# A change to a kernel

A Trainium2 kernel in raw Bass. Each change is traced through the code before it is run; then its result is given, and at the end why.

## The inputs

From the reference program:

~~~python
kernel_name = 'mk_early_fusion_d2_tok_img768_r4_3024fa'
~~~

The reference program's inputs, by name, type and shape:

~~~text
x: float32 [16, 3, 128, 128]
txt: float32 [16, 32, 192]
L0_tok_ln_weight: float32 [3840]
L0_tok_ln_bias: float32 [3840]
L0_tok_proj_weight: float32 [192, 3840]
L0_tok_proj_bias: float32 [192]
L0_attn_W_reduce: float32 [192, 96]
L0_attn_b_reduce: float32 [96]
L0_attn_W_qkv: float32 [96, 288]
L0_attn_b_qkv: float32 [288]
L0_attn_W_proj: float32 [96, 192]
L0_attn_b_proj: float32 [192]
L0_ffn_w_router: float32 [192, 8]
L0_ffn_wi: float32 [8, 192, 768]
L0_ffn_wo: float32 [8, 768, 192]
L1_attn_w_qkv: float32 [576, 192]
L1_attn_w_proj: float32 [192, 192]
L1_attn_b_proj: float32 [192]
L1_ffn_slot_params: float32 [192, 8, 4]
L1_ffn_scale: float32 []
L1_ffn_W_down: float32 [8, 192, 24]
L1_ffn_b_down: float32 [8, 24]
L1_ffn_W_up: float32 [8, 24, 192]
L1_ffn_b_up: float32 [8, 192]
~~~

## The kernel

This version passes the check below. Parts that the changes do not touch are left out, as marked.

~~~python
from contextlib import ExitStack
import concourse.bass as bass
from concourse import mybir
ALU = mybir.AluOpType
ACT = mybir.ActivationFunctionType
F32 = mybir.dt.float32
AX_X = mybir.AxisListType.X
B, C, IMG, PATCH = 16, 3, 128, 16
SIDE = IMG // PATCH
IMG_TOK = SIDE * SIDE
TXT_TOK = 32
N = IMG_TOK + TXT_TOK
D = 192
HD = D // 2
PAIRS = B // 2
PATCH_DIM = PATCH * PATCH * 5 * C
K_IN = C * PATCH * PATCH
K_HALO = C * 4 * PATCH
KT_IN = K_IN // 128
KT = KT_IN + 2
HALO2 = K_HALO - 128
W_TILES = 5 * KT_IN + 1
C1, HEADS0, HDIM0, SEGS = 96, 12, 8, 4
SEG = N // SEGS
GRP = 4
NGRP = HEADS0 // GRP
PADSEG = 32
SCALE0 = float(HDIM0) ** -0.5
E, F = 8, 768
S = 2 * N
CAP = int(2 * 1.25 * S / E)
PADCAP = 64
FT = F // 128
SLOTS = PAIRS * CAP
NS, PS_, HS = 8, 4, 24
NP = NS * PS_
LN_EPS = 1e-5
L1_EPS = 1e-12
L2_EPS = 1e-6
TINY = 1e-18
CONSTS = [("ident", 128), ("ones", 128), ("tri", 96), ("l1mask", 96), ("iota", CAP), ("vmask", 32),
# ... lines 42 to 46 left out
CONST_W = _at
def build(nc, xin, xhalo, txt, wtok, wtok2, lnw, lnb, tokbias, consts, wred, bred, wqkv0, bqkv0, wproj0, bproj0,
          wrouter, wi, wo, wq1, wkv1, wproj1, bproj1, slots, lscale, wdown, bdown, wup, bup, out):
    with ExitStack() as ctx:
        def sb(name, shape, dt=F32):
            return ctx.enter_context(nc.sbuf_tensor("sb_" + name, shape, dt))
        sems = {}
        def sem(name):
            if name not in sems:
                sems[name] = ctx.enter_context(nc.semaphore(name))
            return sems[name]
        PS = ctx.enter_context(nc.psum_tensor("banks", [128, 8, 512], F32))
        cst = sb("cst", [128, CONST_W])
        def const(name, rows=128):
            a, w = CONST_AT[name]
            return cst[0:rows, a:a + w]
# ... lines 63 to 71 left out
        x_k = shared2[:, 0:nx].rearrange("k (q t n) -> k q t n", q=2, t=KT)
        x_sq = shared2[:, nx:2 * nx].rearrange("k (q t n) -> k q t n", q=2, t=KT)
        w_eff = shared2[:, 2 * nx:2 * nx + KT * (D + 1)].rearrange("k (t n) -> k t n", t=KT)
        tok_bias = sb("tok_bias", [128, D])
# ... lines 76 to 87 left out
        mv = sb("mv", [N, 4, 2])
        rs_tmp = sb("rs_tmp", [128, 8, 4])
        rs = sb("rs", [128, 4])
        xn = sb("xn", [N, 4, D])
# ... lines 92 to 116 left out
        comb = shared3[:, 0:4 * E * PADCAP].rearrange("t (q p e c) -> t q p e c", q=2, p=2, e=E)
        xeT = shared2[0:HD].rearrange("k (a e g c) -> k a e g c", a=2, e=E, g=PAIRS)
        wi_sl = sb("wi_sl", [HD, 2, 2, F])
        wo_sl = sb("wo_sl", [128, 2, FT, D])
        hidT = shared4[:].rearrange("f (q t s) -> f q t s", q=2, t=FT)
        e_out = shared[:].rearrange("s (g e) d -> s g e d", g=PAIRS)
        combT = sb("combT", [128, 2, 2, E // 2, N])
        w_q1 = sb("w_q1", [HD, 2, D])
# ... lines 125 to 145 left out
        cmb = sb("cmb", [N, 2, 4, NP])
        c_st = sb("c_st", [N, 3, 4])
        cmbT = sb("cmbT", [128, 4, N])
        dspT = sb("dspT", [128, 2, N])
        d_st = sb("d_st", [128, 3])
        dsp = sb("dsp", [N, 4 * NP])
        x_tT = shared3[:, 0:2 * B * NP].rearrange("k (a s) -> k a s", a=2)
        hidS = shared4[0:HD, 4608:4608 + 2 * B * NP].rearrange("k (a s) -> k a s", a=2)
        y_t = shared2[:, 0:4 * D].rearrange("s (j d) -> s j d", j=4)
        Y_BANK = (4, 5, 6, 0)
        DONE = ((0, 3), (3, 4))
        ident = const("ident")
        ones = const("ones")
        def stand(eng):
            eng.sem_inc(sem("carried_" + ("ve" if eng is nc.vector else "pe")), 1)
        def flip(dst, src):
            rows = src.shape[0]
            return nc.tensor.transpose(dst, src, ident[0:rows, 0:rows])
        block = ctx.enter_context(nc.Block())
        @block.sync
        def _(sp):
            sp.dma_start(cst[:], consts).then_inc(sem("cst_in"), 16)
            sp.dma_start(ln_w[:], lnw).then_inc(sem("lnwb_in"), 16)
            sp.dma_start(ln_b[:], lnb).then_inc(sem("lnwb_in"), 16)
            sp.dma_start(tok_bias[:], tokbias.partition_broadcast(128)).then_inc(sem("tokbias_in"), 16)
            for c in range(3):
                a, b = c * 10, (c + 1) * 10 + (c == 2)
                sp.dma_start(w_tok[:, a:b], wtok[:, a:b]).then_inc(sem(f"wtok_in{c}"), 16)
            sp.dma_start(w_tok2[:], wtok2).then_inc(sem("wtok2_in"), 16)
            sp.dma_start(h[IMG_TOK:N], txt.rearrange("b t d -> t b d")).then_inc(sem("txt_in"), 16)
            for q in range(2):
                sp.dma_start(x_k[:, q, 0:KT - 1], xin[q]).then_inc(sem(f"x_in{q}"), 16)
                sp.dma_start(x_k[0:HALO2, q, KT - 1], xhalo[q]).then_inc(sem(f"x_in{q}"), 16)
            with sp.Fori(1, PAIRS // 2) as i:
                for q in range(2):
                    sp.wait_ge(sem("tok_ps"), i * 2 + (q - 1))
                    sp.dma_start(x_k[:, q, 0:KT - 1], xin[bass.ds(i * 2 + q, 1)]).then_inc(sem(f"x_in{q}"), 16)
                    sp.dma_start(x_k[0:HALO2, q, KT - 1], xhalo[bass.ds(i * 2 + q, 1)]).then_inc(sem(f"x_in{q}"), 16)
            n = 0
            for dst, src in [(w_red[:], wred), (b_red[:], bred), (w_qkv0[:], wqkv0), (b_qkv0[:], bqkv0),
                             (w_proj0[:], wproj0), (b_proj0[:], bproj0.partition_broadcast(N)),
                             (w_router[:], wrouter)]:
                sp.dma_start(dst, src).then_inc(sem("attn0_in"), 16)
            for dst, src in [(w_q1[:], wq1), (w_kv1[:], wkv1), (w_proj1[:], wproj1),
                             (b_proj1[:], bproj1.partition_broadcast(N)), (slot_raw[:], slots),
                             (l_scale[:], lscale.partition_broadcast(HD)), (w_down[:], wdown), (b_down[:], bdown),
                             (w_up[:], wup), (b_up[:], bup)]:
                sp.dma_start(dst, src).then_inc(sem("layer1_in"), 16)
            with sp.Fori(0, E // 2) as i:
                for q in range(2):
                    sp.wait_ge(sem("eo_ps"), i * 4 + 2 * q + 2)
                    sp.dma_start(wi_sl[:, q], wi[bass.ds(i * 2 + q, 1)]).then_inc(sem(f"wexp_in{q}"), 16)
                    sp.dma_start(wo_sl[:, q], wo[bass.ds(i * 2 + q, 1)]).then_inc(sem(f"wexp_in{q}"), 16)
            out_v = out.rearrange("b t d -> t b d")
            for b in range(0, B, 4):
                sp.wait_ge(sem("y_added"), b + 4)
                sp.dma_start(out_v[:, b:b + 4], h[:, b:b + 4]).then_inc(sem("stored"), 16)
            sp.wait_ge(sem("stored"), 16 * (B // 4))
        @block.gpsimd
        def _(gp):
            gp.wait_ge(sem("cst_in"), 16)
            gp.tensor_copy(w_eff[:, :, D], const("mult")).then_inc(sem("mult_ready"), 1)
            gp.memset(qT[:], 0.0).then_inc(sem("pads_zero"), 1)
            gp.memset(h_all[:, 0:4], 0.0).then_inc(sem("pads_zero"), 1)
            gp.memset(h_all[:, B + 4:B + 8], 0.0).then_inc(sem("pads_zero"), 1)
            gp.wait_ge(sem("w_eff"), KT)
            gp.wait_ge(sem("bias_row_ps"), 1)
            gp.memset(shared[:], 0.0).then_inc(sem("pads_zero"), 1)
            gp.wait_ge(sem("attn0_in"), 16 * 7)
            def keep_normalized(i):
                gp.wait_ge(sem("r_xn"), i * 4 + 4)
                gp.tensor_copy(xn2_all[:, bass.ds(i * 4, 4), :], xnr[:]).then_inc(sem("r_kept"), 1)
            with gp.Fori(0, B // 4) as i:
                gp.wait_ge(sem("a_xn"), i * 4 + 4)
                for p in range(4):
                    hp = h_all[:, bass.ds(i * 4 + (4 + p), 1), :]
                    gp.tensor_tensor(hp, hp, b_proj0[:].unsqueeze(1), ALU.add).then_inc(sem("h_biased"), 1)
                keep_normalized(i)
            keep_normalized(B // 4)
            with gp.Fori(0, PAIRS // 2) as i:
                for q in range(2):
                    gp.wait_ge(sem("disp_ps"), i * 4 + 2 * q + 2)
                    if q == 0:
                        gp.wait_ge(sem("r_kept"), B // 4 + 1)
                    gp.tensor_copy(x_disp[:, q], xn2[:, bass.ds(i * 4 + 2 * q, 2), :]).then_inc(sem("xdisp"), 1)
            gp.wait_ge(sem("layer1_in"), 16 * 10)
            gp.wait_ge(sem("xeT"), 2 * PAIRS + 4)
            gp.memset(shared3[:], 0.0).then_inc(sem("pads_zero"), 1)
            with gp.Fori(0, B // 4) as i:
                gp.wait_ge(sem("b_xn"), i * 4 + 4)
                for p in range(4):
                    hp = h[:, bass.ds(i * 4 + p, 1), :]
                    gp.tensor_tensor(hp, hp, b_proj1[:].unsqueeze(1), ALU.add).then_inc(sem("h_biased"), 1)
        @block.tensor
        def _(pe):
            pe.sem_inc(sem("disp_ps"), 4)
            pe.sem_inc(sem("eo_ps"), 4)
            pe.sem_inc(sem("b_h"), 2)
            pe.wait_ge(sem("lnwb_in"), 32)
            for t in range(W_TILES):
                if t % 10 == 0 and t < 30:
                    pe.wait_ge(sem(f"wtok_in{t // 10}"), 16)
                nc.tensor.matmul(PS[:, 0, 0:D], ln_b[:, t:t + 1].to_broadcast([128, 128]), w_tok[:, t],
                                 start=(t == 0), stop=False)
            pe.wait_ge(sem("wtok2_in"), 16)
            nc.tensor.matmul(PS[:, 0, 0:D], ln_b[0:HALO2, W_TILES:W_TILES + 1].to_broadcast([HALO2, 128]), w_tok2[:],
                             start=False, stop=True).then_inc(sem("bias_row_ps"), 1)
            pe.wait_ge(sem("w_eff"), KT)
            for t in range(KT):
                rows = 128 if t < KT - 1 else HALO2
                mm = nc.tensor.matmul(PS[:, 1, 0:D], ones[0:rows], w_eff[0:rows, t, 0:D], start=(t == 0), stop=(t == KT - 1))
            mm.then_inc(sem("col_sum_ps"), 1)
            pe.wait_ge(sem("mult_ready"), 1)
            with pe.Fori(0, PAIRS // 2) as i:
                for q in range(2):
                    pe.wait_ge(sem(f"x_in{q}"), i * 32 + 32)
                    pe.wait_ge(sem("tok_mid"), i * 2 + q + 1)
# ... lines 263 to 271 left out
                    mm.then_inc(sem("tok_ps"), 1)
            pe.wait_ge(sem("attn0_in"), 16 * 7)
            pe.wait_ge(sem("pads_zero"), 4)
            def route_products(i):
# ... lines 276 to 284 left out
                for q in range(2):
                    pe.wait_ge(sem("r_xnT"), i * 2 + q + 1)
                    for p in range(2):
                        for kh in range(2):
                            mm = nc.tensor.matmul(PS[0:N, 4 * q + 3, 4 * N + p * E:4 * N + (p + 1) * E],
                                                  xnT[:, q, kh, p * N:(p + 1) * N], w_router[:, kh],
                                                  start=(kh == 0), stop=(kh == 1))
                    mm.then_inc(sem("r_logit_ps"), 1)
            with pe.Fori(0, B // 4) as i:
                for q in range(2):
                    pe.wait_ge(sem("a_xn"), i * 4 + 2 * q + 2)
                    for p in range(2):
                        for kh in range(2):
                            mm = flip(PS[0:HD, 4 * q, (kh * 2 + p) * N:(kh * 2 + p + 1) * N],
                                      xn[:, 2 * q + p, kh * HD:(kh + 1) * HD])
                    mm.then_inc(sem("a_xnT_ps"), 1)
                for q in range(2):
# ... lines 302 to 377 left out
            with pe.Fori(0, PAIRS // 2) as i:
                for q in range(2):
# ... lines 380 to 382 left out
                    for dh in range(2):
# ... lines 384 to 387 left out
                        mm.then_inc(sem("disp_ps"), 1)
            pe.wait_ge(sem("xeT"), 2 * PAIRS + 4)
            with pe.Fori(0, E // 2) as i:
                for q in range(2):
# ... lines 392 to 413 left out
            def turn_comb(i):
                for q in range(2):
                    for p in range(2):
                        pe.wait_ge(sem("comb"), i * 4 + 2 * q + p + 1)
                        for ep in range(E // 2):
                            mm = flip(PS[:, 4 * q + p, ep * N:(ep + 1) * N],
                                      comb[:, q, p, 2 * ep:2 * ep + 2].rearrange("t e c -> t (e c)"))
                        mm.then_inc(sem("combT_ps"), 1)
            def combine(i):
                for q in range(2):
                    for p in range(2):
                        pe.wait_ge(sem("combT"), i * 4 + 2 * q + p + 1)
                        for ep in range(E // 2):
                            mm = nc.tensor.matmul(PS[0:N, 4 * q + 2, p * D:(p + 1) * D], combT[:, q, p, ep],
                                                  e_out[:, bass.ds(i * 2 + q, 1), ep].rearrange("s g d -> s (g d)"),
                                                  start=(ep == 0), stop=(ep == E // 2 - 1))
                    mm.then_inc(sem("moe_ps"), 1)
# ... lines 431 to 483 left out
            LAST = B // 4 - 1
# ... lines 485 to 537 left out
            def soft_hidden(j):
                pe.wait_ge(sem("s_xtT"), j + 1)
                for mh in range(2):
                    for kh in range(2):
                        mm = nc.tensor.matmul(PS[0:HD, (1, 7)[mh], j * 128:(j + 1) * 128], w_down[:, kh, mh * HD:(mh + 1) * HD],
                                              x_tT[:, kh, j * 128:(j + 1) * 128], start=(kh == 0), stop=(kh == 1))
                mm.then_inc(sem("s_hid_ps"), 1)
            def slot_outputs(j):
                if j >= 2:
                    pe.wait_ge(sem("s_yt"), j - 1)
                for mh in range(2):
                    mm = nc.tensor.matmul(PS[:, 2 + j % 2, 0:D], hidS[:, mh, j * 128:(j + 1) * 128], w_up[:, mh],
                                          start=(mh == 0), stop=(mh == 1))
                mm.then_inc(sem("s_yt_ps"), 1)
            def token_outputs(b):
                j, p = b // 4, b % 4
                pe.wait_ge(sem("s_yt"), j + 1)
                if b >= 4:
                    pe.wait_ge(sem("y_added"), b - 3)
                rows = slice(p * NP, (p + 1) * NP)
                nc.tensor.matmul(PS[0:N, Y_BANK[b % 4], 0:D], cmbT[rows, j], y_t[rows, j], start=True,
                                 stop=True).then_inc(sem("s_y_ps"), 1)
# ... lines 560 to 577 left out
        def _(act):
            def rsqrt_seed(var, tmp, dst, eps, done):
                nc.scalar.activation(tmp, var, ACT.Ln, bias=eps).then_inc(sem("act_ln"), 1)
                act.wait_ge(sem("act_ln"), done)
                return nc.scalar.activation(dst, tmp, ACT.Exp, scale=-0.5)
            act.sem_inc(sem("xeT"), 4)
            act.sem_inc(sem("hidT"), 2)
            eps = eps_col[:, 0:1]
            act.preload_act_table_set("natural_log_exp_and_others")
            act.wait_ge(sem("eps_ready"), 2)
            with act.Fori(0, PAIRS // 2) as i:
                for q in range(2):
                    act.wait_ge(sem(f"x_in{q}"), i * 32 + 32)
                    nc.scalar.activation(x_sq[:, q, 0:KT - 1], x_k[:, q, 0:KT - 1], ACT.Square)
                    nc.scalar.activation(x_sq[0:HALO2, q, KT - 1], x_k[0:HALO2, q, KT - 1], ACT.Square).then_inc(sem("x_sq"), 1)
                    act.wait_ge(sem("tok_var"), i * 2 + q + 1)
                    rsqrt_seed(tok_stat[:, 3:4], tok_stat[:, 4:5], tok_stat[:, 5:6], eps,
                               i * 2 + q + 1).then_inc(sem("tok_seed"), 1)
            LN0 = PAIRS
            act.wait_ge(sem("attn0_in"), 16 * 7)
            act.wait_ge(sem("pads_zero"), 4)
            def norm_seed(i):
                act.wait_ge(sem("a_mv"), i * 4 + 4)
                rsqrt_seed(mv[:, :, 1], rs_tmp[0:N, 0], rs_tmp[0:N, 1], eps[0:N],
                           i * 2 + LN0 + 1).then_inc(sem("a_seed"), 1)
            def route_seed(i):
                act.wait_ge(sem("r_mv"), i * 4 + 4)
                rsqrt_seed(mv[:, :, 1], rs_tmp[0:N, 0], rs_tmp[0:N, 1], eps[0:N],
                           i * 2 + LN0 + 2).then_inc(sem("r_seed"), 1)
            def route_drain(i):
                for q in range(2):
                    act.wait_ge(sem("r_xnT_ps"), i * 2 + q + 1)
                    nc.scalar.copy(xnT[:, q].rearrange("k a t -> k (a t)"), PS[0:HD, 4 * q + 3, 0:4 * N]
                                   ).then_inc(sem("r_xnT"), 1)
                for q in range(2):
                    act.wait_ge(sem("r_logit_ps"), i * 2 + q + 1)
                    nc.scalar.copy(logits_all[:, bass.ds(i * 4 + 2 * q, 2), :],
                                   PS[0:N, 4 * q + 3, 4 * N:4 * N + 2 * E].rearrange("t (p e) -> t p e", p=2)
                                   ).then_inc(sem("r_logit"), 1)
            norm_seed(0)
            with act.Fori(0, B // 4) as i:
                for q in range(2):
                    act.wait_ge(sem("a_xnT_ps"), i * 2 + q + 1)
                    nc.scalar.copy(xnT[:, q].rearrange("k a t -> k (a t)"), PS[0:HD, 4 * q, 0:4 * N]).then_inc(sem("a_xnT"), 1)
                for q in range(2):
                    act.wait_ge(sem("a_xr_ps"), i * 2 + q + 1)
                    nc.scalar.activation(xrT[:, q], PS[0:C1, 4 * q + 1, 0:2 * N], ACT.Identity, bias=b_red[:]
                                         ).then_inc(sem("a_xrT"), 1)
                for q in range(2):
                    nc.scalar.activation(xr_rep[:, q], PS[0:C1, 4 * q + 1, 0:2 * N].rearrange("c (a t) -> c a t", t=SEG)
                                         .unsqueeze(2).to_broadcast([C1, 2 * SEGS, GRP, SEG]), ACT.Identity, bias=b_red[:]
                                         ).then_inc(sem("a_xrT"), 1)
                route_seed(i)
                for q in range(2):
                    act.wait_ge(sem("a_kexp"), i * 2 + q + 1)
                    nc.scalar.activation(qT[:, q, :, :, 0:SEG],
                                         PS[0:C1, 4 * q, 0:2 * N].rearrange("c (p s t) -> c p s t", p=2, s=SEGS),
                                         ACT.Identity, bias=b_qkv0[:, 0:1]).then_inc(sem("a_qT"), 1)
                for q in range(2):
                    act.wait_ge(sem("a_sub"), i * 2 + q + 1)
                    nc.scalar.activation(prob[:, q], prob[:, q], ACT.Exp, scale=SCALE0).then_inc(sem("a_exp"), 1)
                route_drain(i)
                norm_seed(i + 1)
                for q in range(2):
                    for p in range(2):
# ... lines 643 to 645 left out
                for q in range(2):
                    act.wait_ge(sem("a_oT_ps"), i * 2 + q + 1)
                    nc.scalar.activation(oT[:, q], PS[0:C1, 4 * q + 1, 0:2 * N], ACT.Identity, bias=b_qkv0[:, 2:3]
                                         ).then_inc(sem("a_oT"), 1)
            route_seed(B // 4)
# ... lines 651 to 653 left out
            nc.scalar.activation(r_e[:, 1], r_e[:, 0], ACT.Exp).then_inc(sem("r_exp"), 1)
            with act.Fori(0, PAIRS // 2) as i:
                for q in range(2):
                    for dh in range(2):
# ... lines 658 to 661 left out
            act.wait_ge(sem("slot_ss"), 1)
            rsqrt_seed(slot_s[:, 0], slot_s[:, 1], slot_s[:, 2], 0.0, LN1).then_inc(sem("slot_seed"), 1)
            with act.Fori(0, E // 2) as i:
                for q in range(2):
# ... lines 666 to 670 left out
            def drain_comb(i):
                for q in range(2):
                    for p in range(2):
                        act.wait_ge(sem("combT_ps"), i * 4 + 2 * q + p + 1)
                        nc.scalar.copy(combT[:, q, p].rearrange("s e t -> s (e t)"), PS[:, 4 * q + p, 0:E // 2 * N]
                                       ).then_inc(sem("combT"), 1)
            def linear_seed(i):
                act.wait_ge(sem("b_mv"), i * 4 + 4)
                rsqrt_seed(mv[:, :, 1], rs_tmp[0:N, 0], rs_tmp[0:N, 1], eps[0:N], i + LN1 + 1).then_inc(sem("b_seed"), 1)
            def drain_inputs(i):
                for q in range(2):
                    act.wait_ge(sem("b_xnT_ps"), i * 2 + q + 1)
                    nc.scalar.copy(xnT[:, q].rearrange("k a t -> k (a t)"), PS[0:HD, 4 * q + 3, 0:4 * N]
                                   ).then_inc(sem("b_xnT"), 1)
            def drain_keys(i):
                for q in range(2):
                    for p in range(2):
                        act.wait_ge(sem("b_kv"), i * 4 + 2 * q + p + 1)
                        nc.scalar.activation(abs_k[:, q, p], PS[0:N, 4 * q + p, 0:D], ACT.Abs).then_inc(sem("b_absk"), 1)
                    act.wait_ge(sem("b_q_ps"), i * 2 + q + 1)
                    nc.scalar.copy(q1T[:, q].rearrange("k a t -> k (a t)"), PS[0:HD, 4 * q + 2, 0:4 * N]).then_inc(sem("b_q1T"), 1)
            def drain_outputs(i):
                for q in range(2):
                    act.wait_ge(sem("b_oT_ps"), i * 2 + q + 1)
                    nc.scalar.copy(o1T[:, q].rearrange("k p a t -> k (p a t)"), PS[0:HD, 4 * q, 0:4 * N]
                                   ).then_inc(sem("b_o1T"), 1)
            def soft_seed(j):
                act.wait_ge(sem("s_var"), 2 * j + 2)
                rsqrt_seed(soft_st[:, 0:2], soft_st[:, 2:4], soft_st[:, 4:6], 0.0, LN2 + j + 1).then_inc(sem("s_seed"), 1)
            def soft_drain(j):
                act.wait_ge(sem("s_dsp_ps"), j + 1)
                if j > 0:
                    act.wait_ge(sem("s_xt_ps"), j)
                nc.scalar.copy(dsp[:], PS[0:N, 5, 0:128]).then_inc(sem("s_dsp"), 1)
                act.wait_ge(sem("s_cmbT_ps"), j + 1)
                nc.scalar.copy(cmbT[:, j], PS[:, 6, 0:N]).then_inc(sem("s_cmbT"), 1)
            def soft_drain_inputs(j):
                act.wait_ge(sem("s_xt_ps"), j + 1)
                nc.scalar.copy(x_tT[:, :, j * 128:(j + 1) * 128], PS[0:HD, 5, 128:384].rearrange("k (a s) -> k a s", a=2)
                               ).then_inc(sem("s_xtT"), 1)
            LAST = B // 4 - 1
# ... lines 712 to 742 left out
            def soft_gelu(part):
                a, b = DONE[part]
                act.wait_ge(sem("s_hid_ps"), b)
                for mh in range(2):
                    nc.scalar.activation(hidS[:, mh, a * 128:b * 128], PS[0:HD, (1, 7)[mh], a * 128:b * 128], ACT.Gelu,
                                         bias=b_down[:, mh:mh + 1]).then_inc(sem("s_gelu"), 1)
# ... lines 749 to 753 left out
        def _(ve):
            def refine(var, eps, seed, t, dst, base, per, i, k):
                def tick(ins, j):
                    ins.then_inc(sem("dve_newton"), 1)
                    ve.wait_ge(sem("dve_newton"), i * (4 * per) + (base + 4 * k + j))
                tick(ve.scalar_tensor_tensor(t[0], var, eps, seed, ALU.add, ALU.mult), 1)
                tick(ve.tensor_tensor(t[1], t[0], seed, ALU.mult), 2)
                tick(ve.tensor_scalar(t[2], t[1], -0.5, 1.5, ALU.mult, ALU.add), 3)
                tick(ve.tensor_tensor(dst, t[2], seed, ALU.mult), 4)
            ve.sem_inc(sem("e_out"), 4)
            ve.memset(eps_col[:, 0:1], LN_EPS).then_inc(sem("eps_ready"), 1)
            ve.memset(eps_col[:, 1:2], 0.0).then_inc(sem("eps_ready"), 1)
            ve.wait_ge(sem("lnwb_in"), 32)
            ve.wait_ge(sem("wtok_in0"), 16)
            n = 0
            for t in range(KT - 1):
                shifts = range(5 * t, 5 * t + 5) if t < KT_IN else range(5 * t, 5 * t + 1)
                for k in shifts:
                    if k in (10, 20):
                        ve.wait_ge(sem(f"wtok_in{k // 10}"), 16)
                    dst = w_eff[:, t, 0:D]
                    if k == shifts[0]:
                        ins = ve.tensor_scalar(dst, w_tok[:, k], ln_w[:, k:k + 1], None, ALU.mult)
                    else:
                        ve.wait_ge(sem("fold"), n)
                        ins = ve.scalar_tensor_tensor(dst, w_tok[:, k], ln_w[:, k:k + 1], dst, ALU.mult, ALU.add)
                    if k == shifts[-1]:
                        ins.then_inc(sem("w_eff"), 1)
                    else:
                        ins.then_inc(sem("fold"), 1)
                        n += 1
            ve.wait_ge(sem("wtok2_in"), 16)
            ve.tensor_scalar(w_eff[0:HALO2, KT - 1, 0:D], w_tok2[:], ln_w[0:HALO2, W_TILES:W_TILES + 1], None,
                             ALU.mult).then_inc(sem("w_eff"), 1)
            ve.wait_ge(sem("bias_row_ps"), 1)
            ve.wait_ge(sem("tokbias_in"), 16)
            ve.tensor_tensor(bias_row[:], PS[:, 0, 0:D], tok_bias[:], ALU.add).then_inc(sem("bias_row"), 1)
            ve.wait_ge(sem("col_sum_ps"), 1)
            ve.tensor_copy(col_sum[:], PS[:, 1, 0:D]).then_inc(sem("bias_row"), 1)
            ve.wait_ge(sem("bias_row"), 2)
            ve.sem_inc(sem("tok_mid"), 2)
            st = tok_stat
            with ve.Fori(0, PAIRS // 2) as i:
                for q in range(2):
                    ps = PS[:, 2 + q]
                    ve.wait_ge(sem("tok_ps"), i * 2 + q + 1)
                    ve.tensor_scalar(st[:, 0:1], ps[:, D:D + 1], -1.0 / PATCH_DIM, None, ALU.mult).then_inc(sem("tok_m"), 1)
                    ve.tensor_scalar(st[:, 1:2], ps[:, 200:201], 1.0 / PATCH_DIM, None, ALU.mult).then_inc(sem("tok_m"), 1)
                    ve.wait_ge(sem("tok_m"), i * 6 + q * 3 + 2)
                    ve.tensor_tensor(st[:, 2:3], st[:, 0:1], st[:, 0:1], ALU.mult).then_inc(sem("tok_m"), 1)
                    ve.wait_ge(sem("tok_m"), i * 6 + q * 3 + 3)
                    ve.tensor_tensor(st[:, 3:4], st[:, 1:2], st[:, 2:3], ALU.subtract).then_inc(sem("tok_var"), 1)
                    ve.scalar_tensor_tensor(tok_mid[:], col_sum[:], st[:, 0:1], ps[:, 0:D], ALU.mult, ALU.add
                                            ).then_inc(sem("tok_mid"), 1)
                    ve.wait_ge(sem("tok_seed"), i * 2 + q + 1)
                    refine(st[:, 3:4], LN_EPS, st[:, 5:6], [st[:, 6:7], st[:, 7:8], st[:, 8:9]], st[:, 9:10], 0, 2, i, q)
                    ve.wait_ge(sem("tok_mid"), i * 2 + q + 3)
                    for p in range(2):
                        rows = slice(p * IMG_TOK, (p + 1) * IMG_TOK)
                        ve.scalar_tensor_tensor(h[0:IMG_TOK, bass.ds(i * 4 + 2 * q + p, 1), :].rearrange("t b d -> t (b d)"),
                                                tok_mid[rows], st[rows, 9:10], bias_row[rows], ALU.mult, ALU.add
                                                ).then_inc(sem("h_tok"), 1)
            NW0 = 4 * PAIRS
            def moments(i, np_, name, base, per, at=4):
                stand(ve)
                for p in range(np_):
                    ve.bn_stats(stat6[:, p], h_all[:, bass.ds(i * np_ + (at + p), 1), :].rearrange("t b d -> t (b d)")
                                ).then_inc(sem("stat6"), 1)
                for p in range(np_):
                    ve.wait_ge(sem("stat6"), i * per + (base + p + 1))
                    stand(ve)
                    ve.bn_aggr(mv[:, p], stat6[:, p]).then_inc(sem(name + "_mv"), 1)
            def normalize(i, np_, name, dst, scale, at=4):
                for p in range(np_):
                    ve.tensor_scalar(dst[:, p], h_all[:, bass.ds(i * np_ + (at + p), 1), :].rearrange("t b d -> t (b d)"),
                                     mv[:, p, 0:1], scale[0:N, p:p + 1], ALU.subtract, ALU.mult).then_inc(sem(name), 1)
            tmp4 = [rs_tmp[0:N, 2], rs_tmp[0:N, 3], rs_tmp[0:N, 4]]
            ve.wait_ge(sem("txt_in"), 16)
            ve.wait_ge(sem("h_tok"), B)
            ve.wait_ge(sem("attn0_in"), 16 * 7)
            hm = const("headmask", C1).unsqueeze(2).to_broadcast([C1, GRP, 2 * N])
            vm = const("vmask", GRP * SEG)
            every_key = [128, NGRP, 2 * GRP, SEG]
            def norm_rest(i):
                ve.wait_ge(sem("a_seed"), i + 1)
                refine(mv[:, :, 1], LN_EPS, rs_tmp[0:N, 1], tmp4, rs[0:N], NW0, 2, i, 0)
                normalize(i, 4, "a_xn", xn, rs)
            def route_moments(i):
                moments(i, 4, "r", 4, 8, at=0)
            def route_norm(i):
                ve.wait_ge(sem("r_seed"), i + 1)
                refine(mv[:, :, 1], LN_EPS, rs_tmp[0:N, 1], tmp4, rs[0:N], NW0, 2, i, 1)
                normalize(i, 4, "r_xn", xnr, rs, at=0)
            ve.wait_ge(sem("pads_zero"), 4)
            moments(0, 4, "a", 0, 8)
            norm_rest(0)
            with ve.Fori(0, B // 4) as i:
                route_moments(i)
                for q in range(2):
                    ve.wait_ge(sem("a_qk_ps"), i * 2 + q + 1)
                    ve.scalar_tensor_tensor(k_exp[:, q], PS[0:C1, 4 * q, 2 * N:4 * N].unsqueeze(1).to_broadcast([C1, GRP, 2 * N]),
                                            b_qkv0[:, 1:2], hm, ALU.add, ALU.mult).then_inc(sem("a_kexp"), 1)
                route_norm(i)
                for q in range(2):
                    for p in range(2):
# ... lines 859 to 863 left out
                for q in range(2):
# ... lines 865 to 869 left out
                    ve.tensor_tensor(pr, s_ps, smax[:, q].unsqueeze(3).to_broadcast(every_key), ALU.subtract
                                     ).then_inc(sem("a_sub"), 1)
                moments(i + 1, 4, "a", 0, 8)
                for q in range(2):
                    pr = prob[:, q].rearrange("q g p (h k) -> q g (p h) k", k=SEG)
# ... lines 875 to 881 left out
                ve.wait_ge(sem("a_xnT_ps"), i * 2 + 2)
                norm_rest(i + 1)
                for q in range(2):
                    ve.wait_ge(sem("a_proj_ps"), i * 2 + q + 1)
# ... lines 886 to 895 left out
            def wide(x):
                return x.unsqueeze(2).to_broadcast([N, B, E])
            step = [0]
            def then(ins):
                step[0] += 1
                ins.then_inc(sem("r_step"), 1)
                ve.wait_ge(sem("r_step"), step[0])
            rev = const("rev", N).unsqueeze(1).to_broadcast([N, B, E])
            ve.wait_ge(sem("r_logit"), PAIRS + 2)
            then(ve.tensor_reduce(r_top[:, 0], logits[:], AX_X, ALU.max))
            ve.tensor_tensor(r_e[:, 0], logits[:], wide(r_top[:, 0]), ALU.subtract).then_inc(sem("r_shift"), 1)
            def pick(src, best, tmp, dst):
                then(ve.tensor_tensor(tmp, src, wide(best), ALU.is_equal))
                then(ve.tensor_tensor(tmp, tmp, rev, ALU.mult))
                then(ve.tensor_reduce(r_top[:, 1], tmp, AX_X, ALU.max))
                return ve.tensor_tensor(dst, tmp, wide(r_top[:, 1]), ALU.is_equal)
# ... lines 912 to 930 left out
            def place(b):
                return slot_of[:, bass.ds(b, 1), :].rearrange("t b e -> t (b e)").unsqueeze(2).to_broadcast([N, E, CAP])
# ... lines 933 to 961 left out
            def build_comb(i):
                for q in range(2):
                    for p in range(2):
                        cm = comb[:, q, p, :, 0:CAP]
                        b = i * 4 + (2 * q + p)
                        ve.tensor_tensor(cm, iota, place(b), ALU.is_equal).then_inc(sem("comb_hot"), 1)
                        ve.wait_ge(sem("comb_hot"), i * 4 + 2 * q + p + 1)
                        g = gate_of[:, bass.ds(b, 1), :].rearrange("t b e -> t (b e)").unsqueeze(2).to_broadcast([N, E, CAP])
                        ve.tensor_tensor(cm, cm, g, ALU.mult).then_inc(sem("comb"), 1)
# ... lines 971 to 984 left out
            def add_combined(i):
                for q in range(2):
                    ve.wait_ge(sem("moe_ps"), i * 2 + q + 1)
                    hp = h[:, bass.ds(i * 4 + 2 * q, 2), :]
                    ve.tensor_tensor(hp, hp, PS[0:N, 4 * q + 2, 0:2 * D].rearrange("t (p d) -> t p d", p=2), ALU.add
                                     ).then_inc(sem("moe_h"), 1)
                ve.wait_ge(sem("moe_h"), i * 2 + 2)
                moments(i, 4, "b", 2 * B + 8, 4)
                ve.wait_ge(sem("b_seed"), i + 1)
                refine(mv[:, :, 1], LN_EPS, rs_tmp[0:N, 1], tmp4, rs[0:N], NW1, 1, i, 0)
                normalize(i, 4, "b_xn", xn, rs)
# ... lines 996 to 1023 left out
            def add_projected(i):
                for q in range(2):
                    ve.wait_ge(sem("b_proj_ps"), i * 2 + q + 1)
                    ve.wait_ge(sem("h_biased"), i * 4 + (B + 4))
                    hp = h[:, bass.ds(i * 4 + 2 * q, 2), :]
                    ve.tensor_tensor(hp, hp, PS[0:N, 4 * q + 1, 0:2 * D].rearrange("t (p d) -> t p d", p=2), ALU.add
                                     ).then_inc(sem("b_h"), 1)
            def soft_rows(j):
                ve.wait_ge(sem("b_h"), 2 * j + 4)
                moments(j, 4, "s", 3 * B + 8, 4)
                ve.wait_ge(sem("s_mv"), j * 4 + 4)
                ve.tensor_scalar(soft_st[:, 0], mv[:, :, 1], LN_EPS, None, ALU.add).then_inc(sem("s_var"), 1)
                ve.tensor_scalar(soft_st[:, 1], mv[:, :, 1], TINY, None, ALU.max).then_inc(sem("s_var"), 1)
                ve.wait_ge(sem("s_var"), 2 * j + 2)
                ve.wait_ge(sem("s_seed"), j + 1)
                refine(soft_st[:, 0:2], 0.0, soft_st[:, 4:6],
                       [soft_st[:, 6:8], soft_st[:, 8:10], soft_st[:, 10:12]], soft_st[:, 2:4], NW2, 1, j, 0)
                def tick(ins, k):
                    ins.then_inc(sem("s_scale"), 1)
                    ve.wait_ge(sem("s_scale"), j * 5 + k)
# ... lines 1044 to 1071 left out
            LAST = B // 4 - 1
# ... lines 1073 to 1089 left out
            def keep_own(part):
                a, b = DONE[part]
                for mh in range(2):
                    ve.wait_ge(sem("s_gelu"), 2 * part + mh + 1)
                    hv = hidS[:, mh, a * 128:b * 128].rearrange("k (b n s) -> k b n s", n=NS, s=PS_)
                    own = upm[:, mh * NS:(mh + 1) * NS].unsqueeze(1).unsqueeze(3).to_broadcast([HD, (b - a) * 4, NS, PS_])
                    ve.tensor_tensor(hv, hv, own, ALU.mult).then_inc(sem("s_hidm"), 1)
            def add_up_bias(j):
                ve.wait_ge(sem("s_yt_ps"), j + 1)
                ve.tensor_tensor(y_t[:, j], PS[:, 2 + j % 2, 0:D], b_up[:], ALU.add).then_inc(sem("s_yt"), 1)
            def add_soft(b):
                ve.wait_ge(sem("s_y_ps"), b + 1)
                ve.tensor_tensor(h[:, b], h[:, b], PS[0:N, Y_BANK[b % 4], 0:D], ALU.add).then_inc(sem("y_added"), 1)
# ... lines 1103 to 1111 left out
def constants():
# ... lines 1113 to 1119 left out
    c["iota"] = np.tile(np.arange(CAP), (128, 1))
    c["vmask"] = (r[:GRP * SEG, None] // SEG == r[None, :32] // HDIM0)
    c["upmask"] = np.concatenate([(r[:HD, None] // HS + mh * 4 == r[None, :NS]) for mh in range(2)], axis=1)
    c["rev"] = np.tile(E - np.arange(E), (128, 1))
# ... lines 1124 to 1126 left out
    m[:KT_IN] = np.tile((1 + inner[:, None] + inner[None, :]).reshape(-1), C).reshape(KT_IN, 128)
# ... lines 1128 to 1135 left out
def halo(t):
    import numpy as np
    return np.concatenate([t[..., 1:-1, 0], t[..., 1:-1, -1], t[..., 0, 1:-1], t[..., -1, 1:-1]], axis=-1)
def kernel(**inputs):
# ... lines 1140 to 1143 left out
    P = PATCH
# ... lines 1145 to 1151 left out
    xin = allk[:(KT - 1) * 128].reshape(KT - 1, 128, PAIRS, 128).transpose(2, 1, 0, 3)
    xhalo = allk[(KT - 1) * 128:].reshape(HALO2, PAIRS, 128).transpose(1, 0, 2)
    def fold(t):
        t = t.reshape(-1, P, P, 5, C).transpose(3, 4, 1, 2, 0)
        win = np.zeros((5, C, P + 2, P + 2, t.shape[-1]), np.float32)
        for s, (dy, dx) in enumerate([(0, 0), (0, -1), (0, 1), (-1, 0), (1, 0)]):
            win[s, :, 1 + dy:1 + dy + P, 1 + dx:1 + dx + P] = t[s]
        inn = win[:, :, 1:-1, 1:-1].reshape(5, KT_IN, 128, -1).transpose(2, 1, 0, 3).reshape(128, 5 * KT_IN, -1)
        ring = [win[1][:, 1:-1, 0], win[2][:, 1:-1, -1], win[3][:, 0, 1:-1], win[4][:, -1, 1:-1]]
        ring = np.stack(ring, 1).reshape(K_HALO, -1)
        return np.concatenate([inn, ring[:128, None]], 1), ring[128:]
    wtok, wtok2 = fold(v["L0_tok_proj_weight"])
    def columns(t):
        a, b = fold(t[None])
        out = np.zeros((128, W_TILES + 1), np.float32)
        out[:, :W_TILES] = a[..., 0]
        out[:HALO2, W_TILES] = b[:, 0]
        return out
    def halves(w):
        return w.reshape(2, HD, -1).transpose(1, 0, 2)
    wqkv1 = v["L1_attn_w_qkv"].T
    arrays = {
# ... lines 1174 to 1187 left out
        "bup": np.tile(np.repeat(v["L1_ffn_b_up"], PS_, axis=0), (4, 1)),
# ... lines 1189 to 1191 left out
    for name, a in arrays.items():
        a = np.ascontiguousarray(a)
        feeds[f"in_{name}"] = a
        args[name] = nc.dram_tensor(f"in_{name}", a.shape, F32, kind="ExternalInput").ap()
    args["out"] = nc.dram_tensor("out_0", (B, N, D), F32, kind="ExternalOutput").ap()
# ... lines 1197 to 1200 left out
~~~

## The check

Each version is built for the chip and then run in the instruction-level simulator with its race detector on. The run must end, and the outputs must be finite and agree with the reference within bounds. A version can fail by a data race, a semaphore race, a deadlock, NaN or inf, wrong values, a read of memory that it has not written, or a refusal by the build. The simulator fills memory that was never written with NaN and refuses most reads of bytes that still belong to an earlier tile.

## Change 1, to the kernel above

~~~diff
--- before.py
+++ after.py
@@ -152,6 +152,7 @@
         x_tT = shared3[:, 0:2 * B * NP].rearrange("k (a s) -> k a s", a=2)
         hidS = shared4[0:HD, 4608:4608 + 2 * B * NP].rearrange("k (a s) -> k a s", a=2)
         y_t = shared2[:, 0:4 * D].rearrange("s (j d) -> s j d", j=4)
+        W_CHUNKS = (0, 5, 15, 25, W_TILES)
         Y_BANK = (4, 5, 6, 0)
         DONE = ((0, 3), (3, 4))
         ident = const("ident")
@@ -164,28 +165,26 @@
         block = ctx.enter_context(nc.Block())
         @block.sync
         def _(sp):
-            sp.dma_start(cst[:], consts).then_inc(sem("cst_in"), 16)
             sp.dma_start(ln_w[:], lnw).then_inc(sem("lnwb_in"), 16)
             sp.dma_start(ln_b[:], lnb).then_inc(sem("lnwb_in"), 16)
-            sp.dma_start(tok_bias[:], tokbias.partition_broadcast(128)).then_inc(sem("tokbias_in"), 16)
-            for c in range(3):
-                a, b = c * 10, (c + 1) * 10 + (c == 2)
+            for c, (a, b) in enumerate(zip(W_CHUNKS, W_CHUNKS[1:])):
                 sp.dma_start(w_tok[:, a:b], wtok[:, a:b]).then_inc(sem(f"wtok_in{c}"), 16)
             sp.dma_start(w_tok2[:], wtok2).then_inc(sem("wtok2_in"), 16)
+            sp.dma_start(cst[:], consts).then_inc(sem("cst_in"), 16)
+            sp.dma_start(tok_bias[:], tokbias.partition_broadcast(128)).then_inc(sem("tokbias_in"), 16)
             sp.dma_start(h[IMG_TOK:N], txt.rearrange("b t d -> t b d")).then_inc(sem("txt_in"), 16)
             for q in range(2):
                 sp.dma_start(x_k[:, q, 0:KT - 1], xin[q]).then_inc(sem(f"x_in{q}"), 16)
                 sp.dma_start(x_k[0:HALO2, q, KT - 1], xhalo[q]).then_inc(sem(f"x_in{q}"), 16)
-            with sp.Fori(1, PAIRS // 2) as i:
-                for q in range(2):
-                    sp.wait_ge(sem("tok_ps"), i * 2 + (q - 1))
-                    sp.dma_start(x_k[:, q, 0:KT - 1], xin[bass.ds(i * 2 + q, 1)]).then_inc(sem(f"x_in{q}"), 16)
-                    sp.dma_start(x_k[0:HALO2, q, KT - 1], xhalo[bass.ds(i * 2 + q, 1)]).then_inc(sem(f"x_in{q}"), 16)
-            n = 0
             for dst, src in [(w_red[:], wred), (b_red[:], bred), (w_qkv0[:], wqkv0), (b_qkv0[:], bqkv0),
                              (w_proj0[:], wproj0), (b_proj0[:], bproj0.partition_broadcast(N)),
                              (w_router[:], wrouter)]:
                 sp.dma_start(dst, src).then_inc(sem("attn0_in"), 16)
+            with sp.Fori(1, PAIRS // 2) as i:
+                for q in range(2):
+                    sp.wait_ge(sem("tok_ps"), i * 2 + (q - 1))
+                    sp.dma_start(x_k[:, q, 0:KT - 1], xin[bass.ds(i * 2 + q, 1)]).then_inc(sem(f"x_in{q}"), 16)
+                    sp.dma_start(x_k[0:HALO2, q, KT - 1], xhalo[bass.ds(i * 2 + q, 1)]).then_inc(sem(f"x_in{q}"), 16)
             for dst, src in [(w_q1[:], wq1), (w_kv1[:], wkv1), (w_proj1[:], wproj1),
                              (b_proj1[:], bproj1.partition_broadcast(N)), (slot_raw[:], slots),
                              (l_scale[:], lscale.partition_broadcast(HD)), (w_down[:], wdown), (b_down[:], bdown),
@@ -243,13 +242,14 @@
             pe.sem_inc(sem("b_h"), 2)
             pe.wait_ge(sem("lnwb_in"), 32)
             for t in range(W_TILES):
-                if t % 10 == 0 and t < 30:
-                    pe.wait_ge(sem(f"wtok_in{t // 10}"), 16)
+                if t in W_CHUNKS:
+                    pe.wait_ge(sem(f"wtok_in{W_CHUNKS.index(t)}"), 16)
                 nc.tensor.matmul(PS[:, 0, 0:D], ln_b[:, t:t + 1].to_broadcast([128, 128]), w_tok[:, t],
                                  start=(t == 0), stop=False)
             pe.wait_ge(sem("wtok2_in"), 16)
             nc.tensor.matmul(PS[:, 0, 0:D], ln_b[0:HALO2, W_TILES:W_TILES + 1].to_broadcast([HALO2, 128]), w_tok2[:],
                              start=False, stop=True).then_inc(sem("bias_row_ps"), 1)
+            pe.wait_ge(sem("cst_in"), 16)
             pe.wait_ge(sem("w_eff"), KT)
             for t in range(KT):
                 rows = 128 if t < KT - 1 else HALO2
@@ -585,14 +585,19 @@
             eps = eps_col[:, 0:1]
             act.preload_act_table_set("natural_log_exp_and_others")
             act.wait_ge(sem("eps_ready"), 2)
-            with act.Fori(0, PAIRS // 2) as i:
+            def square_and_seed(i, ahead):
                 for q in range(2):
                     act.wait_ge(sem(f"x_in{q}"), i * 32 + 32)
                     nc.scalar.activation(x_sq[:, q, 0:KT - 1], x_k[:, q, 0:KT - 1], ACT.Square)
                     nc.scalar.activation(x_sq[0:HALO2, q, KT - 1], x_k[0:HALO2, q, KT - 1], ACT.Square).then_inc(sem("x_sq"), 1)
                     act.wait_ge(sem("tok_var"), i * 2 + q + 1)
                     rsqrt_seed(tok_stat[:, 3:4], tok_stat[:, 4:5], tok_stat[:, 5:6], eps,
-                               i * 2 + q + 1).then_inc(sem("tok_seed"), 1)
+                               i * 2 + (q + 1 + ahead)).then_inc(sem("tok_seed"), 1)
+            with act.Fori(0, PAIRS // 2 - 1) as i:
+                square_and_seed(i, 0)
+            act.wait_ge(sem("a_mv"), 4)
+            rsqrt_seed(mv[:, :, 1], rs_tmp[0:N, 0], rs_tmp[0:N, 1], eps[0:N], PAIRS - 1).then_inc(sem("a_seed"), 1)
+            square_and_seed(PAIRS // 2 - 1, 1)
             LN0 = PAIRS
             act.wait_ge(sem("attn0_in"), 16 * 7)
             act.wait_ge(sem("pads_zero"), 4)
@@ -614,7 +619,6 @@
                     nc.scalar.copy(logits_all[:, bass.ds(i * 4 + 2 * q, 2), :],
                                    PS[0:N, 4 * q + 3, 4 * N:4 * N + 2 * E].rearrange("t (p e) -> t p e", p=2)
                                    ).then_inc(sem("r_logit"), 1)
-            norm_seed(0)
             with act.Fori(0, B // 4) as i:
                 for q in range(2):
                     act.wait_ge(sem("a_xnT_ps"), i * 2 + q + 1)
@@ -769,8 +773,8 @@
             for t in range(KT - 1):
                 shifts = range(5 * t, 5 * t + 5) if t < KT_IN else range(5 * t, 5 * t + 1)
                 for k in shifts:
-                    if k in (10, 20):
-                        ve.wait_ge(sem(f"wtok_in{k // 10}"), 16)
+                    if k > 0 and k in W_CHUNKS:
+                        ve.wait_ge(sem(f"wtok_in{W_CHUNKS.index(k)}"), 16)
                     dst = w_eff[:, t, 0:D]
                     if k == shifts[0]:
                         ins = ve.tensor_scalar(dst, w_tok[:, k], ln_w[:, k:k + 1], None, ALU.mult)
@@ -793,7 +797,7 @@
             ve.wait_ge(sem("bias_row"), 2)
             ve.sem_inc(sem("tok_mid"), 2)
             st = tok_stat
-            with ve.Fori(0, PAIRS // 2) as i:
+            def tokens(i, done):
                 for q in range(2):
                     ps = PS[:, 2 + q]
                     ve.wait_ge(sem("tok_ps"), i * 2 + q + 1)
@@ -806,14 +810,13 @@
                     ve.scalar_tensor_tensor(tok_mid[:], col_sum[:], st[:, 0:1], ps[:, 0:D], ALU.mult, ALU.add
                                             ).then_inc(sem("tok_mid"), 1)
                     ve.wait_ge(sem("tok_seed"), i * 2 + q + 1)
-                    refine(st[:, 3:4], LN_EPS, st[:, 5:6], [st[:, 6:7], st[:, 7:8], st[:, 8:9]], st[:, 9:10], 0, 2, i, q)
+                    refine(st[:, 3:4], LN_EPS, st[:, 5:6], [st[:, 6:7], st[:, 7:8], st[:, 8:9]], st[:, 9:10], done, 2, i, q)
                     ve.wait_ge(sem("tok_mid"), i * 2 + q + 3)
                     for p in range(2):
                         rows = slice(p * IMG_TOK, (p + 1) * IMG_TOK)
                         ve.scalar_tensor_tensor(h[0:IMG_TOK, bass.ds(i * 4 + 2 * q + p, 1), :].rearrange("t b d -> t (b d)"),
                                                 tok_mid[rows], st[rows, 9:10], bias_row[rows], ALU.mult, ALU.add
                                                 ).then_inc(sem("h_tok"), 1)
-            NW0 = 4 * PAIRS
             def moments(i, np_, name, base, per, at=4):
                 stand(ve)
                 for p in range(np_):
@@ -828,7 +831,17 @@
                     ve.tensor_scalar(dst[:, p], h_all[:, bass.ds(i * np_ + (at + p), 1), :].rearrange("t b d -> t (b d)"),
                                      mv[:, p, 0:1], scale[0:N, p:p + 1], ALU.subtract, ALU.mult).then_inc(sem(name), 1)
             tmp4 = [rs_tmp[0:N, 2], rs_tmp[0:N, 3], rs_tmp[0:N, 4]]
+            with ve.Fori(0, PAIRS // 2 - 1) as i:
+                tokens(i, 0)
             ve.wait_ge(sem("txt_in"), 16)
+            ve.wait_ge(sem("h_tok"), 4)
+            moments(0, 4, "a", 0, 8)
+            ve.wait_ge(sem("a_seed"), 1)
+            refine(mv[:, :, 1], LN_EPS, rs_tmp[0:N, 1], tmp4, rs[0:N], 4 * (PAIRS - 2), 0, 0, 0)
+            normalize(0, 4, "a_xn", xn, rs)
+            tokens(PAIRS // 2 - 1, 4)
+            NW0 = 4 * PAIRS
+            ve.wait_ge(sem("cst_in"), 16)
             ve.wait_ge(sem("h_tok"), B)
             ve.wait_ge(sem("attn0_in"), 16 * 7)
             hm = const("headmask", C1).unsqueeze(2).to_broadcast([C1, GRP, 2 * N])
@@ -845,8 +858,6 @@
                 refine(mv[:, :, 1], LN_EPS, rs_tmp[0:N, 1], tmp4, rs[0:N], NW0, 2, i, 1)
                 normalize(i, 4, "r_xn", xnr, rs, at=0)
             ve.wait_ge(sem("pads_zero"), 4)
-            moments(0, 4, "a", 0, 8)
-            norm_rest(0)
             with ve.Fori(0, B // 4) as i:
                 route_moments(i)
                 for q in range(2):
~~~

### Trace

1. The hunks in order, with derived sizes K_IN=768, KT_IN=6, K_HALO=192, HALO2=64, KT=8, W_TILES=31, PAIRS=8.
 - Names: a new tuple `W_CHUNKS = (0, 5, 15, 25, 31)`.
 - SP: `cst` and `tok_bias` loads move after the weights. `w_tok` arrives in four pieces on `wtok_in0..3`. The seven `attn0_in` loads move ahead of the x loop. `n = 0` goes.
 - PE: chunk waits by `W_CHUNKS`, and a new `cst_in` wait before the `ones` matmuls.
 - ACT: the token loop is cut to 3 trips, then the first `a_seed`, then trip 3. `norm_seed(0)` is removed; `act_ln` numbering is touched.
 - VE: chunk waits. The token loop is cut to 3 trips, then `moments(0)`, `refine`, `normalize` and `tokens(3, 4)`. A `cst_in` wait is new. `dve_newton` numbering and `mv`, `rs_tmp`, `rs`, `xn` are touched.

2. Weight chunks. `zip(W_CHUNKS, W_CHUNKS[1:])` gives 0:5, 5:15, 15:25 and 25:31, so all 31 tiles are loaded, one DMA per semaphore. PE at t=0, 5, 15, 25 waits for `wtok_in0`, 1, 2, 3 ≥ 16. t=31 never occurs, so no `wtok_in4` is waited for. VE waits for `wtok_in0` before the loop. Its k runs 0..29 in six groups of five, then k=30; waits fall at 5, 15 and 25. Each tile is read after its chunk has landed.

3. Who reads `cst` before it lands? GpSimd waits for `cst_in` before `const("mult")`. PE first uses `ones` after its new wait, and `ident` later. VE's printed constants start at `hm`, after its new wait. `tokens` reads `col_sum`, `bias_row`, `tok_stat`, `tok_mid` and the PSUM banks only. `tok_bias` still has `ve.wait_ge(sem("tokbias_in"), 16)` in front. The printed readers are covered.

4. Moved `attn0_in` loads. Formerly they were issued after `tok_ps` reached 6; now nothing holds them. Could a destination overlay live data? The allocations of `w_red` and its neighbours are left out. At the old issue point `x_k`, `x_sq` and `w_eff` were still live for the last token pair, so a placement inside those would already have been destructive. GpSimd's `memset(shared[:])` is ordered against neither issue point by SP. The total remains 7·16=112, matching the waits. No printed line shows an overlay.

5. SP loop and deadlock. Trip 3 waits for `tok_ps` ≥ 5 and ≥ 6. ACT trips 0..2 supply six squares. PE trip 2 waits for `tok_mid` ≥ 5 and 6; VE starts it at 2 and adds two a trip, so it can run. VE ends `tokens(2)` with `tok_mid`=8, `h_tok`=12, `tok_var`=6. It computes moments and waits for `a_seed` ≥ 1. ACT waits for `a_mv` ≥ 4, which VE's four `bn_aggr` give before that wait. ACT then squares trip 3, with `x_in` at 3·32+32=128. PE's trip-3 thresholds 7 and 8 on `tok_mid` are met. No cycle appears.

6. `act_ln`. Trips 0..2 with ahead=0 wait for 1..6. The early seed waits for PAIRS-1=7. Trip 3 with ahead=1 waits for 3·2+2=8 and 9. `route_seed(0)` waits for LN0+2=10, and `norm_seed(1)` for 2+8+1=11. Every threshold equals the number of Ln instructions up to that point.

7. `dve_newton`. `tokens(0)` waits for 1..8, and `tokens(2)` ends at 16+4+4=24. The inserted `refine` has base 24, per 0, i 0: it waits for 25..28. `tokens(3, 4)` starts at 24+4+1=29 and ends at 36. `route_norm(0)` waits for 32+4+1=37 and up; `norm_rest(1)` starts at 8+32+1=41. There is no gap and no duplicate.

8. Is `h` ready for the early moments? `h_tok` ≥ 4 is met by the four writes of `tokens(0)`, at indices 0..3 of `h`. `moments(0, at=4)` reads `h_all` 4..7; the padding memsets of `h_all[:, 0:4]` and of B+4 onward place `h` at offset 4. Text rows have `txt_in` ≥ 16. `stat6` thresholds are 1..4, and route moments continue at 5..8. Before pairs 4..7 are read, VE waits for `h_tok` ≥ 16.

9. Do the scratch buffers survive trip 3? `tokens(3)` uses `tok_stat` and `tok_mid`; the early norm uses `mv`, `rs_tmp`, `rs`, `xn`, and the last four printed names are separate allocations. ACT reads `mv` before `a_seed`, which VE waits for. VE's next rewrite of `mv` is in `route_moments(0)`, after that wait. On ACT, `rs_tmp` is next written after `r_mv` ≥ 4, which follows the early refine on VE. The `refine` ticks cover every read-after-write inside the chain. `normalize` after the fourth tick is covered too.

10. GpSimd now sees `a_xn` ≥ 4 before VE finishes. It adds `b_proj0` into `h_all` 4..7 once `attn0_in` ≥ 112 also holds. VE's stats were already awaited through `stat6`, and `a_xn` counts the four normalize reads. `tokens(3)` writes `h` 12..15, that is `h_all` 16..19. The byte ranges are disjoint. `route_moments(0)` reads `h_all` 0..3, also disjoint.

11. PE can also pass `a_xn` ≥ 4 early. Formerly that wait also meant VE had left token banks 2 and 3. Is anything written there too soon? The printed flips write banks 0 and 4. Bank 0's old reader, `bias_row`, ended before `tok_mid` was seeded. ACT reaches its `a_xnT` copy only after `tok_var` ≥ 8, so VE's bank 2 reads are finished by then. The last bank 3 read is the `tok_mid` instruction with q=1. It is issued after the eighth `tok_var`, so the ACT path does not cover it.

12. Which PE writes to bank 3 can precede a new VE result? `route_products` writes its logits there after `r_xnT`; its earlier flips are left out. The route source `xnr` is made by VE after `tokens(3)`. Scores need `qT`, which ACT makes after `a_kexp`, again a VE product after `tokens(3)`. The value products are in left-out PE lines and could use only ACT's `xr_rep`. Their bank and their waits are not shown. This is the one place where a lost order could surface, and no printed line establishes a conflict.

13. Names and builder. `moments` and `normalize` are defined before the early calls. `NW0` is set before `norm_rest` is first called. Static `bass.ds` indices were already passed by `moments(0, ...)`. Engines are unchanged, and so are operand shapes apart from the `w_tok` chunks. The new semaphore count cannot be totalled from the printed lines.

14. Weighing. The counters agree exactly, the split loops terminate, and the hoisted norm reads finished data. The riskiest new overlap is PE starting attention while VE reads bank 3 for the last token pair. For the scores `a_kexp` closes it; for the value products the deciding lines are left out. The forecast is a pass, with a data race on bank 3 as the main alternative.

Verdict before the run: it passes the check (chance of passing: 69 in 100).

### Result

The version passed the check.

## Why change 1 passed

A near version failed with a data race:

~~~text
RaceCondition: Single-core race (core 0)
READ(sb_cst) without proper synchronization with prior op WRITE(sb_cst) that updates cst_in to 16, but this READ only waited on cst_in >= 0. The prior op is SDMA packets on HWDGE queue of SP (qSPDynamicHW) engines 0,1,2,3,4,5,6,7,8,9,10,11,12,13,14,15 (#7 on engine 0).
Prior Instruction I-59 :  SP DMACopy out=[dt.float32@sb_cst_set:[[576, 128], [1, 576]]] in=[dt.float32@in_consts_set:[[576, 128], [1, 576]]] queue=qSPDynamicHW mode=Copy oob_is_err=True cce_op=AluOpType.bypass single_packet=False ant_dge_precooked=True  update:S[cst_in]+=16
[cut]
~~~

From that version to this one:

~~~diff
--- before.py
+++ after.py
@@ -250,4 +250,5 @@
             nc.tensor.matmul(PS[:, 0, 0:D], ln_b[0:HALO2, W_TILES:W_TILES + 1].to_broadcast([HALO2, 128]), w_tok2[:],
                              start=False, stop=True).then_inc(sem("bias_row_ps"), 1)
+            pe.wait_ge(sem("cst_in"), 16)
             pe.wait_ge(sem("w_eff"), KT)
             for t in range(KT):
@@ -841,4 +842,5 @@
             tokens(PAIRS // 2 - 1, 4)
             NW0 = 4 * PAIRS
+            ve.wait_ge(sem("cst_in"), 16)
             ve.wait_ge(sem("h_tok"), B)
             ve.wait_ge(sem("attn0_in"), 16 * 7)
~~~

The easiest place to break is PE's first read of the constants. Before the change, `cst` was the first DMA SP issued, and PE had waited for later SP loads (`lnwb_in`, the weight chunks, `wtok2_in`) before it read `ones`. The Trainium skill says a DMA's semaphore increment lands only after every earlier write from that SDMA engine. It adds that this gives no order if the earlier DMA used more engines. Here `cst` and the `ln_w` load both span 128 partitions, so likely 16 engines each, and the old order covered `cst`.

Change 1 issues `cst` after `w_tok2`. PE's waits for weights then say nothing about it. `w_eff` comes from VE, whose folds read only weights and `ln_w`. `mult_ready`, which does follow `cst_in` on GpSimd, is awaited only after the `ones` matmuls. What orders the read is `pe.wait_ge(sem("cst_in"), 16)` before them.

The near version lacks that line and also VE's `ve.wait_ge(sem("cst_in"), 16)`, and its run stopped with a READ of `sb_cst` that "only waited on cst_in >= 0" against I-59, the SP load. The reader is cut from the message, but the printed code points to the `ones` matmul. VE's constants from `hm` on are read after VE has waited for `tok_ps`, whose matmuls follow `mult_ready` and so `cst_in`; VE's added wait is therefore not what orders them. The rule comes from the message: a read of what an SP load writes needs a wait that covers the write. How a chip behaves without the wait was not run.

The trace in hindsight. The forecast was right. Step 3 decided it: it found PE's first use of `ones` behind the new wait. It did not say what the move took away, namely the later SP loads that had covered `cst`, and step 14 ranked bank 3 as the main risk instead. Recounted: `act_ln` goes 1..6, 7, 8, 9, 10, 11, and `dve_newton` 25..28, 29..36, 37. Steps 4, 11 and 12 leaned on left-out allocations and PE lines. For the simulator, the pass settles the overlay doubt and the bank 3 doubt, and neither is settled for a chip; the semaphore total of step 13 is settled by the build.

To carry over. When a load is moved later in a DMA queue, list each reader that had waited only on loads issued after it, and check that each now waits, before its first read, for that load's own semaphore, for a load still issued after it in that queue that uses at least the same engines, or for work that itself followed such a wait.
